# A change to a kernel

A Trainium2 kernel in raw Bass. Each change is traced through the code before it is run; then its result is given, and at the end why.

## The inputs

From the reference program:

~~~python
kernel_name = 'mk_gnn_preln_d2_gnn_r8_674d9d'
~~~

The reference program's inputs, by name, type and shape:

~~~text
x: float32 [12500, 128]
src: int32 [200000]
dst: int32 [200000]
edge_attr_16: float32 [200000, 16]
edge_attr_6: float32 [200000, 6]
L0_gnn_W_rbf: float32 [128, 6]
L0_gnn_W1: float32 [128, 128]
L0_gnn_b1: float32 [128]
L0_gnn_W2: float32 [128, 128]
L0_gnn_b2: float32 [128]
L1_gnn_W1: float32 [272, 128]
L1_gnn_b1: float32 [128]
L1_gnn_W2: float32 [128, 128]
L1_gnn_b2: float32 [128]
L1_gnn_W3: float32 [256, 128]
L1_gnn_b3: float32 [128]
L1_gnn_W4: float32 [128, 128]
L1_gnn_b4: float32 [128]
~~~

## The kernel

This version passes the check below. Parts that the changes do not touch are left out, as marked.

~~~python
from contextlib import ExitStack
import numpy as np
import concourse.bass as bass
from concourse import mybir
F32 = mybir.dt.float32
BF16 = mybir.dt.bfloat16
I32 = mybir.dt.int32
ALU = mybir.AluOpType
ACT = mybir.ActivationFunctionType
AX_X = mybir.AxisListType.X
N_NODES, N_EDGES, HID = 12500, 200000, 128
N_RBF, N_EF = 6, 16
LN_EPS = 1e-5
RSQRT_SEED, NEWTON = 0x5F3759DF, 3
P = 128
ROWS = 125
NODE_TILES = N_NODES // ROWS
BT = 4
SPLIT = ROWS // 16 * 16
BN = BT * ROWS
BLOCKS = NODE_TILES // BT
PIECES = 5
PIECE_TILES = NODE_TILES // PIECES
PIECE_BLOCKS = BLOCKS // PIECES
POOL_TILES, DVE_TILES = BT, 2 * BT
K = 8
CHUNK = K * P
FULL = N_EDGES // CHUNK
TAIL = N_EDGES - FULL * CHUNK
TAIL_K = 4
TAIL_ROWS = TAIL // TAIL_K
N_CHUNKS = FULL + 1
RING = 4
GROUPS = N_CHUNKS // RING
OCTET = 2 * RING
OCTETS = GROUPS // 2
LEAD = 2
LAST_LEAD = 2
LEFT = BLOCKS - (OCTETS - 1)
WINDOW = P - N_EF
MIN_P = FULL // 3
assert OCTETS * 2 + 1 == GROUPS and LEFT == 2
assert TAIL_K * TAIL_ROWS == TAIL and GROUPS * RING == N_CHUNKS and MIN_P * 3 == FULL
def gnn_kernel(nc, x, dst, ids, ids_tail, rbf, rbf_tail, ef, ef_tail, w_rbf_t, w1_t, b1, w2_t, b2,
               m1, mb1, m2, mb2, m3, mb3, m4, mb4, out):
    h_table = nc.dram_tensor("h_table", (N_NODES, HID), F32).ap()
    a_table = nc.dram_tensor("a_table", (N_NODES, HID), F32).ap()
    b_table = nc.dram_tensor("b_table", (N_NODES + WINDOW, HID), F32).ap()
    lo_table = nc.dram_tensor("lo_table", (1, N_CHUNKS), F32).ap()
    hi_table = nc.dram_tensor("hi_table", (1, N_CHUNKS), F32).ap()
    with ExitStack() as ctx:
        def sb(name, shape, dt=F32):
            return ctx.enter_context(nc.sbuf_tensor(name, shape, dt))
        def sem(name):
            return ctx.enter_context(nc.semaphore(name))
        def sems(name, n):
            return [sem(f"{name}{i}") for i in range(n)]
        acc = sb("acc", [P, N_NODES + WINDOW])
        node_x = sb("node_x", [ROWS, NODE_TILES * HID])
        node_h = sb("node_h", [P, NODE_TILES * HID])
        gath = sb("gath", [P, RING, K, HID])
        lhs = sb("lhs", [P, RING, CHUNK])
        onehot = sb("onehot", [P, 2, K, WINDOW])
        win_b = sb("win_b", [P, RING, HID])
        idst = sb("idst", [P, RING, 2 * K], I32)
        rel = sb("rel", [P, 2, K])
        iota_w = sb("iota_w", [P, WINDOW])
        chunk_lo = sb("chunk_lo", [P, N_CHUNKS])
        win_lo = sb("win_lo", [P, N_CHUNKS])
        base_i = sb("base_i", [1, N_CHUNKS], I32)
        hi_row = sb("hi_row", [1, N_CHUNKS])
        lo3 = sb("lo3", [MIN_P, 3])
        hi3 = sb("hi3", [MIN_P, 3])
        lo_t = sb("lo_t", [1, 1])
        hi_t = sb("hi_t", [1, 1])
        span = sb("span", [1, N_CHUNKS])
        span_max = sb("span_max", [1, 1])
        span_i = sb("span_i", [1, 1], I32)
        start_node = sb("start_node", [1, OCTET * (OCTETS + 1)])
        slack = sb("slack", [1, N_CHUNKS])
        slack_min = sb("slack_min", [1, 1])
        span_slack = sb("span_slack", [1, 1])
        early_i = sb("early_i", [1, 1], I32)
        sums = sb("sums", [P, WINDOW])
        sums2 = sb("sums2", [P, WINDOW])
        deg = sb("deg", [1, WINDOW])
        ident = sb("ident", [P, P])
        ident_h = sb("ident_h", [P, P], BF16)
        ones_h = sb("ones_h", [P, 1], BF16)
        stats = sb("stats", [ROWS, PIECE_TILES, 6])
        half_sum = sb("half_sum", [ROWS, PIECE_TILES])
        diff = sb("diff", [ROWS, PIECE_TILES])
        squares = sb("squares", [ROWS, PIECE_TILES])
        neg_mean = sb("neg_mean", [ROWS, PIECE_TILES])
        var_eps = sb("var_eps", [ROWS, PIECE_TILES])
        newton = sb("newton", [ROWS, PIECE_TILES])
        seed = sb("seed", [ROWS, PIECE_TILES], I32)
        rstd = sb("rstd", [ROWS, NODE_TILES])
        nmr = sb("nmr", [ROWS, NODE_TILES])
        w_rbf_s = sb("w_rbf_s", [N_RBF, HID])
        w1_s = sb("w1_s", [P, HID])
        w2_s = sb("w2_s", [P, HID])
        m1a_s = sb("m1a_s", [P, HID])
        m1b_s = sb("m1b_s", [P, HID])
        m2_s = sb("m2_s", [P, HID])
        m3a_s = sb("m3a_s", [P, HID])
        m3b_s = sb("m3b_s", [P, HID])
        m4_s = sb("m4_s", [P, HID])
        b1_s = sb("b1_s", [P, 1])
        mb3_s = sb("mb3_s", [P, 1])
        b2_s = sb("b2_s", [ROWS, HID])
        mb1_s = sb("mb1_s", [ROWS, HID])
        mb4_s = sb("mb4_s", [ROWS, HID])
        mb2_s = sb("mb2_s", [1, HID])
        psum = ctx.enter_context(nc.psum_tensor("psum", [P, 8, 512], F32))
        gflat = gath[:, :, :, :].rearrange("p r k f -> p (r k f)")
        dst3 = gflat[0:MIN_P, 0:3 * CHUNK].bitcast(I32).rearrange("p (k e) -> p k e", k=3)
        dst_t = gflat[0:1, 3 * CHUNK:3 * CHUNK + TAIL].bitcast(I32)
        lflat = lhs[:, :, :].rearrange("p r e -> p (r e)")
        u_buf = node_h[:, 0:BN]
        ht_buf = node_h[:, 512:512 + BN]
        h_buf = node_h[0:ROWS, 1024:1536]
        a_stage = node_h[0:ROWS, 1536:2048]
        b_stage = node_h[0:ROWS, 2048:2560]
        zeros = onehot[:, :, :, :].rearrange("p a k w -> p (a k w)")[0:WINDOW, 0:HID]
        ps_pre = psum[:, 0:2, :].rearrange("p a (k f) -> p (a k) f", f=HID)
        ps_oht = psum[:, 2, :].bitcast(BF16)
        ps_sum = psum[:, 3, 0:WINDOW]
        ps_deg = psum[0:1, 3, 256:256 + WINDOW]
        ps_proj = psum[:, 4, 0:WINDOW]
        ps_proj2 = psum[:, 5, 0:WINDOW]
        ps_w2 = psum[0:ROWS, 5, :]
        ps_t = psum[:, 5, 0:BN]
        ps_c = psum[:, 2, 0:BN]
        ps_a, ps_b = psum[0:ROWS, 6, :], psum[0:ROWS, 7, :]
        ps_w4 = psum[0:ROWS, 6, :]
        def node_tiles(ap, j0, n):
            return ap[0:ROWS, bass.ds(j0 * HID, n * HID)]
        def table_rows(t, j0, n):
            return t[bass.ds(j0 * ROWS, n * ROWS), :].rearrange("(j p) f -> p j f", p=ROWS)
        waited = {name: sem(f"waited_{name}") for name in ("dve", "pool", "sp", "act")}
        x_loaded = sems("x_loaded", PIECES)
        dst_loaded = sem("dst_loaded")
        weights_loaded = sem("weights_loaded")
        extremes_ready = sem("extremes_ready")
        extremes_stored = sem("extremes_stored")
        extremes_loaded = sem("extremes_loaded")
        span_steps = sem("span_steps")
        span_ready = sem("span_ready")
        consts_ready = sem("consts_ready")
        ident_zero = sem("ident_zero")
        ident_ready = sem("ident_ready")
        acc_zeroed = sem("acc_zeroed")
        zeros_ready = sem("zeros_ready")
# ... lines 155 to 169 left out
        window_step = sems("window_step", 2)
        window_ready = sems("window_ready", 2)
        rel_ready = sems("rel_ready", 2)
        onehot_ready = sems("onehot_ready", 2)
# ... lines 174 to 205 left out
        N_WEIGHTS = 15 + RING
        H_STORES = 32 * (PIECES + 2)
# ... lines 208 to 210 left out
        def act_blocks_done(n):
            return min(PIECE_BLOCKS * (n + 1), DVE_J0 // BT)
        from_one = [*mixed, *acc_added, *sums_copied, turned_copied, w2_done, x2_ready, ht_copied,
                    xh_ready, b_ready, c_ready, a_stored, b_stored, w4_done, y_ready]
        def done(n):
            return n + 1
        def sweeps(eng):
            eng.wait_ge(span_ready, 2)
            widest = eng.value_load(span_i[0:1, 0:1], min_val=0, max_val=N_NODES - 1)
            return widest // WINDOW + 1
        def steer(eng):
            return eng.value_load(early_i[0:1, 0:1], min_val=0, max_val=1)
        def shape_of(i, r):
            return (TAIL_K, TAIL_ROWS) if i is LAST and r == RING - 1 else (K, P)
        LAST = "last"
        def number(i):
            return GROUPS - 1 if i is LAST else i
        def following(i, r):
            if r + 1 < RING:
                return i, r + 1
            return None if i is LAST else (i + 1, 0)
        def gathered_count(i, r):
            return 16 * K * number(i) + 16 * shape_of(i, r)[0]
        block = ctx.enter_context(nc.Block())
        @block.sync
        def _(sp):
            def load_nodes(tile, table, j0, n, done):
                dram = table_rows(table, j0, n)
                on_chip = tile.rearrange("p (j f) -> p j f", f=HID)
                for lo, hi in ((0, SPLIT), (SPLIT, ROWS)):
                    sp.dma_start(on_chip[lo:hi], dram[lo:hi]).then_inc(done, 16)
            def store_nodes(table, j0, n, tile, done):
                dram = table_rows(table, j0, n)
                on_chip = tile.rearrange("p (j f) -> p j f", f=HID)
                for lo, hi in ((0, SPLIT), (SPLIT, ROWS)):
                    sp.dma_start(dram[lo:hi], on_chip[lo:hi]).then_inc(done, 16)
# ... lines 247 to 254 left out
            for tile, src in ((w_rbf_s[:, :], w_rbf_t), (w1_s[:, :], w1_t), (w2_s[:, :], w2_t),
                              (m1a_s[:, :], m1[0:HID, :]), (m1b_s[:, :], m1[HID:2 * HID, :]),
                              (m2_s[:, :], m2), (m3a_s[:, :], m3[0:HID, :]), (m3b_s[:, :], m3[HID:2 * HID, :]),
                              (m4_s[:, :], m4), (b1_s[:, :], b1), (mb3_s[:, :], mb3), (mb2_s[:, :], mb2),
                              (b2_s[:, :], b2.partition_broadcast(ROWS)), (mb1_s[:, :], mb1.partition_broadcast(ROWS)),
                              (mb4_s[:, :], mb4.partition_broadcast(ROWS))):
# ... lines 261 to 277 left out
            for ready, count, j0, n in ((dve_h_ready, 1, DVE_J0, DVE_TILES),
# ... lines 279 to 281 left out
                store_nodes(h_table, j0, n, node_tiles(node_h, j0, n), h_stored)
            n_sweeps = sweeps(sp)
            early = steer(sp)
            def load_chunk(layer, q, i, r):
                k, rows = shape_of(i, r)
# ... lines 287 to 294 left out
                else:
                    src = ef_tail if tail else ef[bass.ds(c * N_EF, N_EF), :]
                    sp.dma_start(lhs[WINDOW:P, r, 0:k * rows], src).then_inc(feats_loaded[1][r], 16)
                    sp.wait_ge(b_stored, done(32 * BLOCKS))
                    base = sp.value_load(base_i[0:1, bass.ds(c, 1)], min_val=0, max_val=N_NODES)
                    sp.dma_start(win_b[0:WINDOW, r, :], b_table[bass.ds(base, WINDOW), :]
                                 ).then_inc(feats_loaded[1][r], 16)
            def store_ab(j):
                sp.wait_ge(a_ready, j + 1)
                store_nodes(a_table, j * BT, BT, a_stage, a_stored)
                sp.wait_ge(b_ready, done(j + 1))
                store_nodes(b_table, j * BT, BT, b_stage, b_stored)
            def store_out(j):
                sp.wait_ge(y_ready, done(j + 1))
                store_nodes(out, j * BT, BT, node_tiles(node_x, j * BT, BT), out_stored)
            def edge_sweeps(layer, store_block):
                with sp.Fori(0, n_sweeps) as q:
                    sp.wait_ge(window_ready[layer], q + 1)
                    sp.sem_inc(waited["sp"], 1)
                    for s in range(2 * OCTET):
                        load_chunk(layer, q, s // RING, s % RING)
                    with sp.Fori(2, OCTETS) as p:
                        for s in range(OCTET):
                            load_chunk(layer, q, 2 * p + s // RING, s % RING)
                            if s == RING:
                                with sp.If(early > 0):
                                    store_block(p - 2)
                    for r in range(RING):
                        load_chunk(layer, q, LAST, r)
                with sp.Fori(early * (BLOCKS - LEFT - 1), BLOCKS) as j:
                    store_block(j)
            edge_sweeps(0, store_ab)
            sp.wait_ge(zeros_stored, 16)
            edge_sweeps(1, store_out)
            sp.wait_ge(out_stored, 32 * BLOCKS)
            sp.wait_ge(h_stored, H_STORES)
            sp.wait_ge(weights_loaded, 16 * N_WEIGHTS)
        @block.gpsimd
        def _(pool):
            nc.gpsimd.iota(iota_w[:, :], pattern=[[1, WINDOW]], base=0, channel_multiplier=0,
                           allow_small_or_imprecise_dtypes=True).then_inc(consts_ready, 1)
            nc.gpsimd.iota(start_node[:, :].rearrange("p (a b) -> p a b", b=OCTET),
                           pattern=[[BN, OCTETS + 1], [0, OCTET]], base=0, channel_multiplier=0,
                           allow_small_or_imprecise_dtypes=True).then_inc(consts_ready, 1)
            nc.gpsimd.memset(ones_h[:, :], 1.0).then_inc(consts_ready, 1)
            nc.gpsimd.memset(ident[:, :], 0.0).then_inc(ident_zero, 1)
            nc.gpsimd.memset(ident_h[:, :], 0.0).then_inc(ident_zero, 1)
            nc.gpsimd.memset(zeros, 0.0).then_inc(zeros_ready, 1)
            pool.wait_ge(ident_zero, 2)
            nc.gpsimd.affine_select(out=ident[:, :], in_=ident[:, :], compare_op=ALU.not_equal, fill=1.0,
                                    base=0, pattern=[[-1, P]], channel_multiplier=1).then_inc(ident_ready, 1)
            nc.gpsimd.affine_select(out=ident_h[:, :], in_=ident_h[:, :], compare_op=ALU.not_equal, fill=1.0,
                                    base=0, pattern=[[-1, P]], channel_multiplier=1).then_inc(ident_ready, 1)
            nc.gpsimd.memset(acc[:, :], 0.0).then_inc(acc_zeroed, 1)
            pool.wait_ge(norm_ready, PIECES)
            for j in range(POOL_J0, NODE_TILES):
                nc.gpsimd.tensor_scalar(node_h[0:ROWS, j * HID:(j + 1) * HID], node_x[:, j * HID:(j + 1) * HID],
                                        rstd[:, j:j + 1], nmr[:, j:j + 1], ALU.mult, ALU.add
                                        ).then_inc(pool_h_step, 1)
            pool.wait_ge(pool_h_step, POOL_TILES)
            hv = node_tiles(node_h, POOL_J0, POOL_TILES)
            nc.gpsimd.tensor_scalar(hv, hv, 0.0, None, ALU.max).then_inc(pool_h_ready, 1)
            n_sweeps = sweeps(pool)
            def gather_group(layer, table, q, i):
                for r in range(RING):
                    k, rows = shape_of(i, r)
                    pool.wait_ge(ids_loaded[layer][r], 16 * (q * GROUPS + number(i) + 1))
                    pool.sem_inc(waited["pool"], 1)
                    for t in range(k):
                        pool.indirect_dma_start(
                            out=gath[0:rows, r, t, :], out_offset=None, in_=table,
                            in_offset=bass.IndirectOffsetOnAxis(ap=idst[0:rows, r, t:t + 1], axis=0),
                        ).then_inc(gathered[layer][r], 16)
            def edge_sweeps(layer, table):
                pool.sem_inc(counted_anew[layer], 1)
                with pool.Fori(0, n_sweeps) as q:
                    with pool.Fori(0, GROUPS - 1) as i:
                        gather_group(layer, table, q, i)
                    gather_group(layer, table, q, LAST)
                    for r in range(RING):
                        pool.wait_ge(gathered[layer][r], gathered_count(LAST, r))
                    pool.wait_ge(mixed[layer], done((q + 1) * N_CHUNKS))
                    pool.sem_inc(waited["pool"], 1)
                    nc.gpsimd.inc_swdge_sem(gathered[layer], [gathered_count(LAST, r) for r in range(RING)],
                                            mode="sub")
                    pool.sem_inc(counted_anew[layer], 1)
            pool.wait_ge(h_stored, H_STORES)
            edge_sweeps(0, h_table)
            pool.wait_ge(a_stored, done(32 * BLOCKS))
            edge_sweeps(1, a_table)
        @block.scalar
        def _(act):
            for s in from_one:
                act.sem_inc(s, 1)
            def normalise(j):
                for t in range(BT):
                    col = bass.ds(j * BT + t, 1)
                    last = nc.scalar.activation(node_tiles(node_h, j * BT + t, 1), node_tiles(node_x, j * BT + t, 1),
                                                ACT.Relu, bias=nmr[:, col], scale=rstd[:, col])
                last.then_inc(h_ready, 1)
            for n in range(PIECES):
                act.wait_ge(norm_ready, n + 1)
                normalise(n * PIECE_BLOCKS)
                with act.Fori(n * PIECE_BLOCKS + 1, act_blocks_done(n)) as j:
                    normalise(j)
            n_sweeps = sweeps(act)
            early = steer(act)
            def copy_sums(layer, g):
                act.wait_ge(summed[layer], RING + g + 1)
                if layer == 1:
                    nc.scalar.copy(deg[:, :], ps_deg)
                nc.scalar.copy(sums[:, :], ps_sum).then_inc(sums_copied[layer], 1)
            def silu_block(j, layer, bias):
                act.wait_ge(w4_done if layer else w2_done, done(j))
                act.sem_inc(waited["act"], 1)
                nc.scalar.activation(u_buf, acc[:, bass.ds(j * BN, BN)], ACT.Silu, **bias
                                     ).then_inc(v_ready if layer else u_ready, 1)
            def normalise2(j):
                act.wait_ge(norm2_ready, j + 1)
                act.wait_ge(xh_ready, done(j))
                act.sem_inc(waited["act"], 1)
                for t in range(BT):
                    last = nc.scalar.activation(h_buf[:, t * HID:(t + 1) * HID], node_tiles(node_x, j * BT + t, 1),
                                                ACT.Relu, bias=nmr[:, t:t + 1], scale=rstd[:, t:t + 1])
                last.then_inc(h2_ready, 1)
            def copy_ht(j):
                act.wait_ge(ht_ready, j + 1)
                nc.scalar.copy(ht_buf, ps_t).then_inc(ht_copied, 1)
            def keep_c(j):
                act.wait_ge(c_done, j + 1)
                act.sem_inc(waited["act"], 1)
                nc.scalar.activation(acc[:, bass.ds(j * BN, BN)], ps_c, ACT.Identity, bias=mb3_s[:, 0:1]
                                     ).then_inc(c_ready, 1)
            def block_part0(s, j, q=None):
                if s == 2:
                    if q is not None:
                        act.wait_ge(acc_added[0], done(q * N_CHUNKS + OCTET * (j + 1) + LEAD))
                    silu_block(j, 0, {"bias": b1_s[:, 0:1]})
                if s == 5:
                    normalise2(j)
                    copy_ht(j)
                if s == 7:
                    keep_c(j)
            with act.Fori(0, n_sweeps) as q:
                for s in range(OCTET):
                    copy_sums(0, q * N_CHUNKS + s)
                with act.Fori(1, OCTETS) as p:
                    for s in range(OCTET):
                        copy_sums(0, q * N_CHUNKS + p * OCTET + s)
                        if s in (2, 5, 7):
                            with act.If(early > 0):
                                block_part0(s, p - 1, q)
                with act.If(early > 0):
                    act.wait_ge(acc_added[0], done(q * N_CHUNKS + OCTETS * OCTET - LAST_LEAD))
                    block_part0(2, BLOCKS - LEFT)
                for r in range(RING):
                    copy_sums(0, q * N_CHUNKS + OCTETS * OCTET + r)
                    if r == 0:
                        with act.If(early > 0):
                            block_part0(5, BLOCKS - LEFT)
                            block_part0(7, BLOCKS - LEFT)
            act.wait_ge(acc_added[0], done(n_sweeps * N_CHUNKS))
            with act.Fori(early * (BLOCKS - 1), BLOCKS) as j:
                for s in (2, 5, 7):
                    block_part0(s, j)
            def copy_turned(q, i, r):
                k, rows = shape_of(i, r)
                g = q * N_CHUNKS + RING * number(i) + r
                act.wait_ge(feats_loaded[1][r], 32 * (q * GROUPS + number(i) + 1))
                act.wait_ge(turned, g + 1)
                nc.scalar.copy(lhs[0:WINDOW, r, 0:k * rows], ps_oht[0:WINDOW, 0:k * rows]).then_inc(turned_copied, 1)
            def silu_messages(q, i, r):
                k, rows = shape_of(i, r)
                act.wait_ge(mixed[1], done(q * N_CHUNKS + RING * number(i) + r + 1))
                nc.scalar.activation(gath[0:rows, r, 0:k, :], gath[0:rows, r, 0:k, :], ACT.Silu
                                     ).then_inc(messages_ready, 1)
            def copy_projection(g):
                act.wait_ge(projected[1], g + 1)
                nc.scalar.copy(sums2[:, :], ps_proj).then_inc(projection_copied, 1)
            def step(q, i, r, first=False):
                g = q * N_CHUNKS + RING * number(i) + r
                if not first:
                    copy_projection(g - 1)
                silu_messages(q, i, r)
                if following(i, r):
                    copy_turned(q, *following(i, r))
                copy_sums(1, g)
            with act.Fori(0, n_sweeps) as q:
                copy_turned(q, 0, 0)
                for s in range(OCTET):
                    step(q, s // RING, s % RING, first=(s == 0))
                with act.Fori(1, OCTETS) as p:
                    for s in range(OCTET):
                        step(q, 2 * p + s // RING, s % RING)
                        if s == 2:
                            with act.If(early > 0):
                                act.wait_ge(acc_added[1], done(q * N_CHUNKS + OCTET * p + LEAD))
                                silu_block(p - 1, 1, {})
                with act.If(early > 0):
                    act.wait_ge(acc_added[1], done(q * N_CHUNKS + OCTETS * OCTET - LAST_LEAD))
                    silu_block(BLOCKS - LEFT, 1, {})
                for r in range(RING):
                    step(q, LAST, r)
                copy_projection((q + 1) * N_CHUNKS - 1)
            act.wait_ge(acc_added[1], done(n_sweeps * N_CHUNKS))
            with act.Fori(early * (BLOCKS - 1), BLOCKS) as j:
                silu_block(j, 1, {})
        @block.vector
        def _(dve):
            def tile_stats(j0, n):
                for t in range(n):
                    last = nc.vector.bn_stats(stats[:, t, :], node_tiles(node_x, j0 + t, 1))
                return last
            def rstd_of(n, at, step, before, ready):
                count = [before]
                def after(*instructions):
                    for ins in instructions:
                        ins.then_inc(step, 1)
                    count[0] += len(instructions)
                    dve.wait_ge(step, count[0])
                dve.wait_ge(step, before)
                mean_e, sq_e = stats[:, 0:n, 1], stats[:, 0:n, 2]
                mean_o, sq_o = stats[:, 0:n, 4], stats[:, 0:n, 5]
                hs, df, sq, nm = half_sum[:, 0:n], diff[:, 0:n], squares[:, 0:n], neg_mean[:, 0:n]
                ve, y, t = var_eps[:, 0:n], rstd[:, at:at + n], newton[:, 0:n]
                after(nc.vector.tensor_scalar(hs, mean_o, -0.5, None, ALU.mult),
                      nc.vector.tensor_tensor(df, mean_e, mean_o, ALU.subtract),
                      nc.vector.tensor_tensor(sq, sq_e, sq_o, ALU.add))
                after(nc.vector.scalar_tensor_tensor(out=nm, in0=mean_e, scalar=-0.5, in1=hs,
                                                     op0=ALU.mult, op1=ALU.add),
                      nc.vector.scalar_tensor_tensor(out=ve, in0=df, scalar=0.25, in1=df,
# ... lines 526 to 537 left out
            RSTD_STEPS = 9 + 3 * NEWTON
# ... lines 539 to 565 left out
            nc.vector.tensor_scalar(slack[:, last:N_CHUNKS], chunk_lo[0:1, last:N_CHUNKS],
                                    -float(BN * (BLOCKS - 1)), None, ALU.add).then_inc(span_steps, 1)
            nc.vector.tensor_scalar(span_slack[:, :], span_max[:, :], -1.0, float(WINDOW - 1), ALU.mult, ALU.add
                                    ).then_inc(span_steps, 1)
# ... lines 570 to 575 left out
            nc.vector.tensor_scalar(early_i[:, :], slack_min[:, :], 0.0, None, ALU.is_ge).then_inc(span_ready, 1)
            n_sweeps = sweeps(dve)
            early = steer(dve)
            def base_row(layer):
                nc.vector.tensor_scalar(base_i[:, :], win_lo[0:1, :], float(N_NODES), None, ALU.min
                                        ).then_inc(window_ready[layer], 1)
            def build_onehot(layer, q, i, r, chunks_summed):
                k, rows = shape_of(i, r)
                c = RING * number(i) + r
                dve.wait_ge(ids_loaded[layer][r], 16 * (q * GROUPS + number(i) + 1))
                nc.vector.tensor_scalar(rel[0:rows, r % 2, 0:k], idst[0:rows, r, k:2 * k],
                                        win_lo[0:rows, bass.ds(c, 1)], None, ALU.subtract).then_inc(rel_ready[layer], 1)
                dve.wait_ge(summed[layer], RING + chunks_summed)
                dve.wait_ge(rel_ready[layer], q * N_CHUNKS + c + 1)
                nc.vector.tensor_tensor(onehot[0:rows, r % 2, 0:k, :],
                                        rel[0:rows, r % 2, 0:k].unsqueeze(2).broadcast_to([rows, k, WINDOW]),
                                        iota_w[0:rows, :].unsqueeze(1).broadcast_to([rows, k, WINDOW]),
                                        ALU.is_equal).then_inc(onehot_ready[layer], 1)
            def mix(layer, q, i, r):
                k, rows = shape_of(i, r)
                g = q * N_CHUNKS + RING * number(i) + r
                dve.wait_ge(products_ready[layer], g + 1)
                dve.wait_ge(gathered[layer][r], gathered_count(i, r))
                gv = gath[0:rows, r, 0:k, :]
                nc.vector.tensor_tensor(gv, gv, ps_pre[0:rows, 0:k, :], ALU.add if layer else ALU.mult
                                        ).then_inc(mixed[layer], 1)
            def add_window(layer, q, c):
                g = q * N_CHUNKS + c
                base = dve.value_load(base_i[0:1, bass.ds(c, 1)], min_val=0, max_val=N_NODES)
                dve.wait_ge(updated if layer else projected[0], g + 1)
                dve.wait_ge(acc_added[layer], done(g))
                av = acc[:, bass.ds(base, WINDOW)]
                nc.vector.tensor_tensor(av, av, ps_proj2 if layer else ps_proj, ALU.add
                                        ).then_inc(acc_added[layer], 1)
            def take_x2(j):
                dve.wait_ge(w2_done, done(j + 1))
                xb = node_tiles(node_x, j * BT, BT)
                nc.vector.tensor_tensor(xb, xb, ps_w2, ALU.add).then_inc(x2_ready, 1)
                dve.wait_ge(x2_ready, done(j + 1))
                dve.sem_inc(waited["dve"], 1)
                tile_stats(j * BT, BT).then_inc(stats2_step, 1)
                rstd_of(BT, 0, stats2_step, j * (RSTD_STEPS + 1) + 1, norm2_ready)
            def take_residual(j):
                dve.wait_ge(h2_ready, j + 1)
                xb = node_tiles(node_x, j * BT, BT)
                nc.vector.tensor_tensor(xb, xb, h_buf, ALU.add).then_inc(xh_step, 1)
                dve.wait_ge(xh_step, j + 1)
                xv = xb.rearrange("p (j f) -> p j f", f=HID)
                nc.vector.tensor_tensor(xv, xv, mb4_s[:, :].unsqueeze(1).broadcast_to([ROWS, BT, HID]), ALU.add
                                        ).then_inc(xh_ready, 1)
            def keep_ab(j):
                dve.wait_ge(a_done, j + 1)
                dve.wait_ge(a_stored, done(32 * j))
                nc.vector.tensor_copy(a_stage, ps_a).then_inc(a_ready, 1)
                dve.wait_ge(b_done, j + 1)
                dve.wait_ge(b_stored, done(32 * j))
                nc.vector.tensor_tensor(b_stage.rearrange("p (j f) -> p j f", f=HID),
                                        ps_b.rearrange("p (j f) -> p j f", f=HID),
                                        mb1_s[:, :].unsqueeze(1).broadcast_to([ROWS, BT, HID]), ALU.add
                                        ).then_inc(b_ready, 1)
            def block_part0(s, j):
                if s == 4:
                    take_x2(j)
                if s == 6:
                    take_residual(j)
                if s == 7:
                    keep_ab(j)
            def block_part1(s, j):
                if s == 4:
                    dve.wait_ge(w4_done, done(j + 1))
                    xb = node_tiles(node_x, j * BT, BT)
                    nc.vector.tensor_tensor(xb, xb, ps_w4, ALU.add).then_inc(y_ready, 1)
            def first_windows(layer):
                nc.vector.tensor_copy(win_lo[:, :], chunk_lo[:, :]).then_inc(window_step[layer], 1)
                dve.wait_ge(window_step[layer], 1)
                base_row(layer)
            def edge_sweeps(layer, block_part, parts, last_parts):
                def step(q, i, r, first=False):
                    c = RING * number(i) + r
                    mix(layer, q, i, r)
                    if following(i, r):
                        build_onehot(layer, q, *following(i, r), q * N_CHUNKS + c)
                    if not first:
                        add_window(layer, q, c - 1)
                with dve.Fori(0, n_sweeps) as q:
                    dve.wait_ge(window_ready[layer], q + 1)
                    dve.wait_ge(counted_anew[layer], q + 1)
                    build_onehot(layer, q, 0, 0, q * N_CHUNKS)
                    for s in range(OCTET):
                        step(q, s // RING, s % RING, first=(s == 0))
                    with dve.Fori(1, OCTETS) as p:
                        for s in range(OCTET):
                            step(q, 2 * p + s // RING, s % RING)
                            if s in parts:
                                with dve.If(early > 0):
                                    block_part(s, p - 1)
                    for r in range(RING):
                        if r in last_parts:
                            with dve.If(early > 0):
                                for s in last_parts[r]:
                                    block_part(s, BLOCKS - LEFT)
                        step(q, LAST, r)
                    add_window(layer, q, N_CHUNKS - 1)
                    dve.wait_ge(acc_added[layer], done((q + 1) * N_CHUNKS))
                    nc.vector.tensor_scalar(win_lo[:, :], win_lo[:, :], float(WINDOW), None, ALU.add
                                            ).then_inc(window_step[layer], 1)
                    dve.wait_ge(window_step[layer], q + 2)
                    base_row(layer)
                with dve.Fori(early * (BLOCKS - 1), BLOCKS) as j:
                    for s in parts:
                        block_part(s, j)
            first_windows(0)
            dve.wait_ge(weights_loaded, 16 * N_WEIGHTS)
            for n in range(PIECES):
                dve.wait_ge(h_ready, act_blocks_done(n))
                if n == PIECES - 1:
                    dve.wait_ge(pool_h_ready, 1)
                    dve.wait_ge(dve_h_ready, 1)
                xv = node_tiles(node_x, n * PIECE_TILES, PIECE_TILES).rearrange("p (j f) -> p j f", f=HID)
                nc.vector.tensor_tensor(xv, xv, b2_s[:, :].unsqueeze(1).broadcast_to([ROWS, PIECE_TILES, HID]),
                                        ALU.add).then_inc(bias_added, 1)
            dve.wait_ge(acc_zeroed, 1)
            dve.wait_ge(zeros_stored, 16)
            dve.wait_ge(bias_added, PIECES)
            edge_sweeps(0, block_part0, (4, 6, 7), {0: (4,), 1: (6,), 2: (7,)})
            dve.wait_ge(c_ready, done(BLOCKS))
            first_windows(1)
            edge_sweeps(1, block_part1, (4,), {1: (4,)})
        @block.tensor
        def _(pe):
            pe.wait_ge(weights_loaded, 16 * N_WEIGHTS)
            pe.wait_ge(consts_ready, 3)
            pe.wait_ge(ident_ready, 2)
            for layer in range(2):
                pe.sem_inc(summed[layer], RING)
            n_sweeps = sweeps(pe)
            early = steer(pe)
            def turn(q, i, r):
                k, rows = shape_of(i, r)
                g = q * N_CHUNKS + RING * number(i) + r
                pe.wait_ge(turned_copied, done(g))
                pe.wait_ge(onehot_ready[1], g + 1)
                oh = onehot[0:rows, r % 2, 0:k, :].bitcast(BF16)
                for t in range(k):
                    last = nc.tensor.transpose(ps_oht[0:WINDOW, t * rows:(t + 1) * rows],
                                               oh[:, t, 1:2 * WINDOW:2], ident_h[0:rows, 0:rows])
                last.then_inc(turned, 1)
            def products(layer, q, i, r):
                k, rows = shape_of(i, r)
                g = q * N_CHUNKS + RING * number(i) + r
                pe.wait_ge(mixed[layer], done(g))
                if layer == 0:
                    pe.wait_ge(feats_loaded[0][r], 16 * (q * GROUPS + number(i) + 1))
                else:
                    pe.wait_ge(turned_copied, done(g + 1))
                for t in range(k):
                    if layer == 0:
                        last = nc.tensor.matmul(ps_pre[0:rows, t, :], lhs[0:N_RBF, r, t * rows:(t + 1) * rows],
                                                w_rbf_s[:, :], start=True, stop=True)
                    else:
                        last = nc.tensor.matmul(ps_pre[0:rows, t, :], lhs[:, r, t * rows:(t + 1) * rows],
                                                win_b[:, r, :], start=True, stop=True)
                last.then_inc(products_ready[layer], 1)
            def sum_messages(layer, q, i, r):
                k, rows = shape_of(i, r)
                g = q * N_CHUNKS + RING * number(i) + r
                pe.wait_ge(sums_copied[layer], done(g))
                pe.wait_ge(onehot_ready[layer], g + 1)
                if layer:
                    pe.wait_ge(messages_ready, g + 1)
                else:
                    pe.wait_ge(mixed[0], done(g + 1))
                for t in range(k):
                    last = nc.tensor.matmul(ps_sum, gath[0:rows, r, t, :], onehot[0:rows, r % 2, t, :],
                                            start=(t == 0), stop=(t == k - 1))
                if layer == 1:
                    oh = onehot[0:rows, r % 2, 0:k, :].bitcast(BF16)
                    for t in range(k):
                        last = nc.tensor.matmul(ps_deg, ones_h[0:rows, :], oh[:, t, 1:2 * WINDOW:2],
                                                 start=(t == 0), stop=(t == k - 1))
                last.then_inc(summed[layer], 1)
            def project(layer, g):
                pe.wait_ge(sums_copied[layer], done(g + 1))
                pe.wait_ge(acc_added[layer], done(g))
                if layer == 0:
                    nc.tensor.matmul(ps_proj, w1_s[:, :], sums[:, :], start=True, stop=True).then_inc(projected[0], 1)
                    return
                nc.tensor.matmul(ps_proj, m2_s[:, :], sums[:, :], start=True, stop=False)
                nc.tensor.matmul(ps_proj, mb2_s[:, :], deg[:, :], start=False, stop=True).then_inc(projected[1], 1)
                pe.wait_ge(projection_copied, g + 1)
                nc.tensor.matmul(ps_proj2, m3b_s[:, :], sums2[:, :], start=True, stop=True).then_inc(updated, 1)
            def block_product(j, into, weights, finished):
                for t in range(BT):
                    last = nc.tensor.matmul(into[:, t * HID:(t + 1) * HID], u_buf[:, t * ROWS:(t + 1) * ROWS],
                                            weights, start=True, stop=True)
                last.then_inc(finished, 1)
            def turn_h(j):
                pe.wait_ge(x2_ready, done(j + 1))
                pe.wait_ge(h2_ready, j + 1)
                for t in range(BT):
                    last = nc.tensor.transpose(ps_t[:, t * ROWS:(t + 1) * ROWS], h_buf[:, t * HID:(t + 1) * HID],
                                               ident[0:ROWS, 0:ROWS])
                last.then_inc(ht_ready, 1)
            def times_w1_w3(j):
                pe.wait_ge(ht_copied, done(j + 1))
                pe.wait_ge(b_ready, done(j))
                for into, weights, finished in ((ps_a, m1a_s, a_done), (ps_b, m1b_s, b_done)):
                    for t in range(BT):
                        last = nc.tensor.matmul(into[:, t * HID:(t + 1) * HID], ht_buf[:, t * ROWS:(t + 1) * ROWS],
                                                weights[:, :], start=True, stop=True)
                    last.then_inc(finished, 1)
                pe.wait_ge(c_ready, done(j))
                nc.tensor.matmul(ps_c, m3a_s[:, :], ht_buf, start=True, stop=True).then_inc(c_done, 1)
            def block_part0(s, j):
                if s == 3:
                    pe.wait_ge(u_ready, j + 1)
                    pe.wait_ge(ht_copied, done(j))
                    block_product(j, ps_w2, w2_s[:, :], w2_done)
                if s == 5:
                    turn_h(j)
                if s == 6:
                    times_w1_w3(j)
            def block_part1(s, j):
                if s == 3:
                    pe.wait_ge(v_ready, j + 1)
                    pe.wait_ge(y_ready, done(j))
                    block_product(j, ps_w4, m4_s[:, :], w4_done)
            def edge_sweeps(layer, block_part, parts, last_parts):
                def step(q, i, r, first=False):
                    if not first:
                        project(layer, q * N_CHUNKS + RING * number(i) + r - 1)
                    if layer and following(i, r):
                        turn(q, *following(i, r))
                    sum_messages(layer, q, i, r)
                    if following(i, r):
                        products(layer, q, *following(i, r))
                with pe.Fori(0, n_sweeps) as q:
                    if layer:
                        turn(q, 0, 0)
                    products(layer, q, 0, 0)
                    for s in range(OCTET):
                        step(q, s // RING, s % RING, first=(s == 0))
                    with pe.Fori(1, OCTETS) as p:
                        for s in range(OCTET):
                            step(q, 2 * p + s // RING, s % RING)
                            if s in parts:
                                with pe.If(early > 0):
                                    block_part(s, p - 1)
                    for r in range(RING):
                        if r in last_parts:
                            with pe.If(early > 0):
                                for s in last_parts[r]:
                                    block_part(s, BLOCKS - LEFT)
                        step(q, LAST, r)
                    project(layer, (q + 1) * N_CHUNKS - 1)
                with pe.Fori(early * (BLOCKS - 1), BLOCKS) as j:
                    for s in parts:
                        block_part(s, j)
            edge_sweeps(0, block_part0, (3, 5, 6), {0: (3,), 1: (5, 6)})
            edge_sweeps(1, block_part1, (3,), {0: (3,)})
def kernel(**inputs):
    import concourse.bacc as _bacc
    from concourse.bass_utils import run_bass_kernel_spmd as _run
    a = {k: np.asarray(v) for k, v in inputs.items()}
    full = FULL * CHUNK
    def by_chunk(v):
        return v[:full].reshape(FULL * P, K), v[full:].reshape(TAIL_ROWS, TAIL_K)
    def features(v):
        n = v.shape[1]
        body = v[:full].reshape(FULL, P, K, n).transpose(0, 3, 2, 1).reshape(FULL * n, CHUNK)
        tail = v[full:].reshape(TAIL_ROWS, TAIL_K, n).transpose(2, 1, 0).reshape(n, TAIL)
        return body, tail
    (src, src_tail), (dst, dst_tail) = by_chunk(a["src"]), by_chunk(a["dst"])
    rbf, rbf_tail = features(a["edge_attr_6"])
    ef, ef_tail = features(a["edge_attr_16"])
    laid = {
        "x": a["x"], "dst": a["dst"],
        "ids": np.concatenate([src, dst], axis=1), "ids_tail": np.concatenate([src_tail, dst_tail], axis=1),
        "rbf": rbf, "rbf_tail": rbf_tail, "ef": ef, "ef_tail": ef_tail,
        "w_rbf_t": a["L0_gnn_W_rbf"].T, "w1_t": a["L0_gnn_W1"].T, "b1": a["L0_gnn_b1"][:, None],
        "w2_t": a["L0_gnn_W2"].T, "b2": a["L0_gnn_b2"][None, :],
        "m1": a["L1_gnn_W1"], "mb1": a["L1_gnn_b1"][None, :], "m2": a["L1_gnn_W2"], "mb2": a["L1_gnn_b2"][None, :],
        "m3": a["L1_gnn_W3"], "mb3": a["L1_gnn_b3"][:, None], "m4": a["L1_gnn_W4"], "mb4": a["L1_gnn_b4"][None, :],
    }
    nc = _bacc.Bacc("TRN2", target_bir_lowering=False, num_devices=1)
    arrays, args = {}, []
    for name, v in laid.items():
        v = np.ascontiguousarray(v)
        arrays[f"in_{name}"] = v
        args.append(nc.dram_tensor(f"in_{name}", v.shape, mybir.dt.from_np(v.dtype), kind="ExternalInput").ap())
    out = nc.dram_tensor("out_0", (N_NODES, HID), F32, kind="ExternalOutput").ap()
    gnn_kernel(nc, *args, out)
    r = _run(nc, [arrays], core_ids=[0])
    return r.results[0]["out_0"]
~~~

## The check

Each version is built for the chip and then run in the instruction-level simulator with its race detector on. The run must end, and the outputs must be finite and agree with the reference within bounds. A version can fail by a data race, a semaphore race, a deadlock, NaN or inf, wrong values, a read of memory that it has not written, or a refusal by the build. The simulator fills memory that was never written with NaN and refuses most reads of bytes that still belong to an earlier tile.

## Change 1, to the kernel above

~~~diff
--- before.py
+++ after.py
@@ -81,6 +81,7 @@
         slack_min = sb("slack_min", [1, 1])
         span_slack = sb("span_slack", [1, 1])
         early_i = sb("early_i", [1, 1], I32)
+        warm = sb("warm", [1, 1])
         sums = sb("sums", [P, WINDOW])
         sums2 = sb("sums2", [P, WINDOW])
         deg = sb("deg", [1, WINDOW])
@@ -449,10 +450,11 @@
                     block_part0(2, BLOCKS - LEFT)
                 for r in range(RING):
                     copy_sums(0, q * N_CHUNKS + OCTETS * OCTET + r)
-                    if r == 0:
-                        with act.If(early > 0):
-                            block_part0(5, BLOCKS - LEFT)
-                            block_part0(7, BLOCKS - LEFT)
+                    for last_r, s in ((0, 5), (2, 7)):
+                        if r == last_r:
+                            with act.If(early > 0):
+                                block_part0(s, BLOCKS - LEFT)
+            nc.scalar.activation(warm[:, :], b1_s[0:1, 0:1], ACT.Silu)
             act.wait_ge(acc_added[0], done(n_sweeps * N_CHUNKS))
             with act.Fori(early * (BLOCKS - 1), BLOCKS) as j:
                 for s in (2, 5, 7):
@@ -670,17 +672,19 @@
                                 with dve.If(early > 0):
                                     block_part(s, p - 1)
                     for r in range(RING):
+                        step(q, LAST, r)
                         if r in last_parts:
                             with dve.If(early > 0):
                                 for s in last_parts[r]:
                                     block_part(s, BLOCKS - LEFT)
-                        step(q, LAST, r)
                     add_window(layer, q, N_CHUNKS - 1)
                     dve.wait_ge(acc_added[layer], done((q + 1) * N_CHUNKS))
                     nc.vector.tensor_scalar(win_lo[:, :], win_lo[:, :], float(WINDOW), None, ALU.add
                                             ).then_inc(window_step[layer], 1)
                     dve.wait_ge(window_step[layer], q + 2)
                     base_row(layer)
+                if layer == 0:
+                    first_windows(1)
                 with dve.Fori(early * (BLOCKS - 1), BLOCKS) as j:
                     for s in parts:
                         block_part(s, j)
@@ -697,9 +701,8 @@
             dve.wait_ge(acc_zeroed, 1)
             dve.wait_ge(zeros_stored, 16)
             dve.wait_ge(bias_added, PIECES)
-            edge_sweeps(0, block_part0, (4, 6, 7), {0: (4,), 1: (6,), 2: (7,)})
+            edge_sweeps(0, block_part0, (4, 6, 7), {0: (4,), 1: (6, 7)})
             dve.wait_ge(c_ready, done(BLOCKS))
-            first_windows(1)
             edge_sweeps(1, block_part1, (4,), {1: (4,)})
         @block.tensor
         def _(pe):
@@ -776,7 +779,7 @@
                     last = nc.tensor.transpose(ps_t[:, t * ROWS:(t + 1) * ROWS], h_buf[:, t * HID:(t + 1) * HID],
                                                ident[0:ROWS, 0:ROWS])
                 last.then_inc(ht_ready, 1)
-            def times_w1_w3(j):
+            def times_w1(j):
                 pe.wait_ge(ht_copied, done(j + 1))
                 pe.wait_ge(b_ready, done(j))
                 for into, weights, finished in ((ps_a, m1a_s, a_done), (ps_b, m1b_s, b_done)):
@@ -784,6 +787,7 @@
                         last = nc.tensor.matmul(into[:, t * HID:(t + 1) * HID], ht_buf[:, t * ROWS:(t + 1) * ROWS],
                                                 weights[:, :], start=True, stop=True)
                     last.then_inc(finished, 1)
+            def times_w3(j):
                 pe.wait_ge(c_ready, done(j))
                 nc.tensor.matmul(ps_c, m3a_s[:, :], ht_buf, start=True, stop=True).then_inc(c_done, 1)
             def block_part0(s, j):
@@ -794,7 +798,9 @@
                 if s == 5:
                     turn_h(j)
                 if s == 6:
-                    times_w1_w3(j)
+                    times_w1(j)
+                if s == 7:
+                    times_w3(j)
             def block_part1(s, j):
                 if s == 3:
                     pe.wait_ge(v_ready, j + 1)
@@ -831,7 +837,7 @@
                 with pe.Fori(early * (BLOCKS - 1), BLOCKS) as j:
                     for s in parts:
                         block_part(s, j)
-            edge_sweeps(0, block_part0, (3, 5, 6), {0: (3,), 1: (5, 6)})
+            edge_sweeps(0, block_part0, (3, 5, 6, 7), {0: (3,), 1: (5, 6), 3: (7,)})
             edge_sweeps(1, block_part1, (3,), {0: (3,)})
 def kernel(**inputs):
     import concourse.bacc as _bacc
~~~

### Trace

1. The hunks, in order.
- New SBUF tensor `warm` [1,1] fp32.
- ACT, layer 0, last group: part 5 (`normalise2`, `copy_ht`) stays at r=0; part 7 (`keep_c`) moves to r=2. Block BLOCKS-LEFT = 23.
- ACT: new Silu from `b1_s[0:1,0:1]` into `warm`, with no wait and no increment.
- DVE last group, both layers: block parts now follow `step(q, LAST, r)`.
- DVE: `first_windows(1)` moves before layer 0's final block loop; it touches `win_lo`, `base_i`, `window_step[1]`, `window_ready[1]`.
- DVE layer 0 last parts become {0:(4,), 1:(6,7)}.
- PE: `times_w1_w3` splits into s=6 (`ps_a`, `ps_b`) and s=7 (`ps_c`, bank 2, `c_done`); last parts become {0:(3,), 1:(5,6), 3:(7,)}.

2. Numbers. N_CHUNKS=196, GROUPS=49, OCTETS=24, BLOCKS=25. The last group is chunks 192..195. The case traced is q=0, early=1. With early=0 every block runs in the final loops.

3. Deadlock in the octets? PE part 7 for j=p-1 follows step s=7 and waits `c_ready >= done(j)`, which keep_c(j-1) gave one octet earlier. ACT runs `copy_sums(8p+7)`, then `keep_c` waiting `c_done >= j+1`. PE's step 7 holds project(8p+6), sum(8p+7) and products(8p+8); these need ACT copies only up to 8p+6, plus DVE progress. DVE's keep_ab at s=7 needs `a_done`, given at s=6. No cycle forms for p=1, 12 or 23.

4. Deadlock in the last group, layer 0?
- PE order: W2(23), step 192, turn_h, times_w1, step 193, step 194, times_w3, step 195, project(195).
- ACT order: silu(23), copy 192, normalise2, copy_ht, copy 193, copy 194, keep_c, copy 195.
- DVE order: step 192, take_x2, step 193, residual, keep_ab, step 194, step 195.
- DVE step 192 needs products(192) and project(191), both available. take_x2 needs `w2_done`, given by W2(23).
- turn_h needs `x2_ready` and `h2_ready`. DVE gives the first after step 192; ACT gives the second after copy 192 and `norm2_ready`.
- DVE step 193: mix needs products(193) from PE step 192. `build_onehot(194)` waits `summed >= 4+193`, meaning sum(192) is done. `add_window(192)` needs project(192), in PE step 193, behind times_w1, which needs `ht_copied` 25 (copy_ht) and `b_ready >= done(23)` (keep_ab(22)). Neither depends on DVE step 193.
- keep_c waits `c_done` 24. PE step 194 needs copies 193 only, so times_w3 arrives.
Every wait is met.

5. Layer 1 last group. DVE part 4 now follows step 193 and waits `w4_done >= done(24)`, which PE gives before step 192. No cycle.

6. The delayed `times_w3(j)` reads `ht_buf`. The next writer is `copy_ht(j+1)` on ACT, behind `ht_ready`, incremented by the last transpose of turn_h(j+1), which is later in PE order. ACT has also passed `c_done >= j+1` in keep_c(j) before that. The `ps_c` rewrite is guarded by `pe.wait_ge(c_ready, done(j))`. keep_c(23) overwrites `acc[11500:12000]` later than before; silu(23) read it earlier, and `w2_done` orders that read through PE to `c_done`. Bank 5 keeps its `ht_copied` and `x2_ready` waits. These accesses stay ordered.

7. `warm`. ACT has no direct `weights_loaded` wait, but `copy_sums` waits on `summed` increments from PE, which began with `pe.wait_ge(weights_loaded, 16 * N_WEIGHTS)`. `b1_s` is therefore written and ordered. `warm` is written once and never read. The operands are legal fp32 SBUF.

8. `first_windows(1)` against layer-0 accesses on DVE. The copy into `win_lo` follows `dve.wait_ge(window_step[layer], q + 2)` and then `base_row(0)`, which reads `win_lo[0:1,:]` and writes `base_i`. The copy is a same-engine write after that read, with no wait between. Before the change, the final block loop (at least block 24) stood between them, with waits on DVE's own later increments such as `x2_ready` and `xh_step`. Those waits implied that `base_row(0)` had completed. Now `nc.vector.tensor_copy(win_lo[:, :], chunk_lo[:, :])` is the very next instruction, and DVE never waits on `window_ready[0] >= n_sweeps+1`. The Trainium skill, "VectorE: DVE Perf Modes", states that the drain is not a visibility fence and measures stale read-after-write; for write-after-read the Trainium skill does not say. The second `base_i` write is behind `window_step[1] >= 1`, an increment of a later DVE instruction. The `win_lo` pair remains an unguarded access pair.

9. Does SP start layer 1 too early? `window_ready[1]` now rises before layer 0's final blocks. SP reaches `edge_sweeps(1)` only after its own `store_ab(24)`, which waits `a_ready >= 25` and `b_ready >= done(25)`. Previously the wait on `window_ready[1]` also carried `c_ready >= done(25)`. SP loads write `idst`, `lhs[112:128]` and `win_b`; layer 0 used `lhs[0:6]`, finished before keep_ab(24) on DVE. The `b_table` read waits `b_stored >= done(800)`. Part of load_chunk is left out. The printed loads are ordered.

10. Bank 2 at the layer boundary. `ps_oht` and `ps_c` share bank 2. PE's `turn(0,0,0)` waits `onehot_ready[1] >= 1`, given by DVE after the kept `dve.wait_ge(c_ready, done(BLOCKS))`. keep_c(24) has finished reading by then. The layer-1 `acc` adds sit behind the same wait.

11. SP reading `base_i` in layer 0. The printed value_load is in the layer-1 branch only. DVE's layer-0 value_loads precede `base_row(0)`, each consumed by an `add_window` that DVE waited on through `acc_added`.

12. Semaphore counts. `c_done`, `a_done`, `window_step[1]` and `window_ready[1]` receive the same totals as before. The thresholds on each are unchanged, and each semaphore keeps a single incrementing engine.

13. Moved DVE parts, data. take_x2(23) reads `ps_w2` in bank 5, which layer 0 projections (bank 4) do not touch. take_residual reads `h_buf` after `h2_ready`, and normalise2(24) waits `xh_ready >= done(24)`. keep_ab(23) waits `a_stored >= done(736)`. SP stores block 22 in its final loop, after issuing the last loads. Those loads reuse ring slots freed by chunks 188..191, all earlier than this point.

14. Weighing. No deadlock, wrong value or build refusal follows from the printed lines. One new unguarded pair exists on every schedule: `base_row(0)` reading `win_lo` and the immediately following `tensor_copy` writing it, both on DVE. The kernel guards its other same-engine reuses by waits (`window_step`, `acc_added`, `rel_ready`), and the move removed the waits that ordered this pair. The in-order DVE queue makes corrupted values unlikely, and the `base_i` result of that read is overwritten unused. The forecast is a reported data race on `win_lo` at the end of layer 0, with a pass as the close alternative if queue order counts for write-after-read.

Verdict before the run: it fails with a data race (chance of passing: 42 in 100).

### Result

The version failed with a data race.

~~~text
RaceCondition: Single-core race (core 0)
WRITE(win_lo) without proper synchronization with prior op READ(win_lo) which is DVE instruction #1682, but this WRITE is only synchronized with DVE instructions through #1681.
Prior Instruction I-4183 : DVE TensorScalarPtr wait:S[window_step0]>=R[DVE_tmp_4180] out=[dt.int32@base_i_set:[[196, 1], [1, 196]]] in=[dt.float32@win_lo_set:[[196, 1], [1, 196]], 12500] op0=AluOpType.min reverse0=False op1=AluOpType.bypass reverse1=False apply_transpose=False is_tensor_scalar_addr=False is_scalar_tensor_tensor=False is_tensor_tensor_scan=False negate_second_output=False  update:S[window_ready0]++1
Current Instruction I-4190 : DVE TensorCopy out=[dt.float32@win_lo_set:[[196, 128], [1, 196]]] in=[dt.float32@chunk_lo_set:[[196, 128], [1, 196]]]  update:S[window_step1]++1
~~~

## Trying a fix

Step 8 found it: READ(win_lo) #1682, I-4183, is `base_row(0)`, and the racing WRITE I-4190 is the `tensor_copy` of the moved `first_windows(1)`, synchronized only through #1681. The repair can wait for that read's own increment of `window_ready0`, which reaches `n_sweeps + 1`.

~~~diff
--- before.py
+++ after.py
@@ -685,4 +685,5 @@
                     base_row(layer)
                 if layer == 0:
+                    dve.wait_ge(window_ready[0], n_sweeps + 1)
                     first_windows(1)
                 with dve.Fori(early * (BLOCKS - 1), BLOCKS) as j:
~~~

`window_ready[0]` gets one increment from `first_windows(0)` and one per sweep, so the wait is reachable and counts the last `base_row(0)`. That orders its read of `win_lo` and its write of `base_i` before the new copies. The main risks are too high a count, which would deadlock, and a second race hidden behind the first, perhaps in the left-out part of `load_chunk`. The printed orders hold, so a pass is likely. Chance of passing: 88 in 100.

The patched version passed the check.

The pass confirms that the wait orders the reported pair and that its count is reachable; the patched version was not run on a chip. The patch cures the fault and keeps every moved line. It gives up only back-to-back issue of `base_row(0)` and the copy. The forecast's possible race in `load_chunk` was a guess at left-out lines, and none was reported.

## Why change 1 failed

The rule comes from the message: for two compute instructions on VectorE, a write after a read needs a wait or an explicit drain even on one engine; queue order does not count. In the passing kernel the final block loop always ran block 24 in between, where `dve.wait_ge(x2_ready, done(j + 1))` waits on a later VectorE instruction.

No printed line uses the `base_i` of that read before `base_row(1)` rewrites it, so likely only the checker objects (chip not run).

The trace in hindsight. The forecast of the trace was right, and step 8 decided it: it named the pair and the absent wait that the patched version adds. The result settles step 14's doubt about queue order.

Step 9's "finished before keep_ab(24) on DVE" holds: TensorE's `products` reads `lhs[0:6]`, and VectorE's `mix` waits on `products_ready` before VectorE reaches `keep_ab(24)`. Step 6 leaves out the first link of its chain: TensorE is ordered after the `silu(23)` read by its wait on `u_ready`, and `w2_done` and `c_done` come after that wait; the order itself holds. Step 3's "need ACT copies only up to 8p+6" holds on recount.

Step 9 rested partly on the left-out lines of `load_chunk`, and so did what steps 11 and 13 say of SP. No second fault was reported; the pass of the patched version supports steps 3 to 7 and 10 in the simulator.

To carry over. When a block is moved earlier on one engine's queue in raw Bass, check its accesses against those of the instructions that now come before it and touch the same buffer, where at least one of the two writes, and check whether the waits that were jumped over were the ones that ordered the pair.
